# A change to a kernel

A Trainium2 kernel in raw Bass. Each change is traced through the code before it is run; then its result is given, and at the end why.

## The inputs

The reference program's inputs, by name, type and shape:

~~~text
x: float32 [1250, 1024]
src: int32 [20000]
dst: int32 [20000]
edge_type_8: int32 [20000]
L0_gnn_rms_w: float32 [1024]
L0_gnn_W_down: float32 [1024, 256]
L0_gnn_Wl: float32 [256, 256]
L0_gnn_Wr: float32 [256, 256]
L0_gnn_att: float32 [4, 64]
L0_gnn_W_up: float32 [256, 1024]
L1_gnn_W: float32 [1024, 1024]
L1_gnn_a: float32 [1, 2048]
L2_gnn_weight: float32 [8, 1024, 1024]
L2_gnn_root: float32 [1024, 1024]
L2_gnn_bias: float32 [1024]
L2_gnn_w_gate: float32 [2048, 1024]
L2_gnn_b_gate: float32 [1024]
L3_gnn_W: float32 [1024, 1024]
L3_gnn_b: float32 [1024]
~~~

## The kernel

This version passes the check below. Parts that the changes do not touch are left out, as marked.

~~~python
import concourse.bass as bass
from concourse import mybir
from contextlib import ExitStack
F32 = mybir.dt.float32
F32R = mybir.dt.float32r
F16 = mybir.dt.float16
I32 = mybir.dt.int32
ALU = mybir.AluOpType
ACT = mybir.ActivationFunctionType
AX = mybir.AxisListType
P = 128
N = 1250
D = 1024
E = 20000
NT = -(-N // P)
NP = NT * P
TAIL = N - (NT - 1) * P
KD = D // P
HALF = 512
R = 8
HID, H, DH = 256, 4, 64
HK = HID // P
EP = 125
EC = E // EP
G = 4
CH = EC // G
CE = G * P
# ... lines 28 to 31 left out
LN_EPS = 1e-5
class Phase(ExitStack):
    def __init__(self, nc):
        super().__init__()
        self.nc, self.sems = nc, []
        self.callback(self.clear)
    def sem(self, name):
        self.sems.append(self.nc.alloc_semaphore(name))
        return self.sems[-1]
    def clear(self):
        self.nc.clear_and_free_semaphores(self.sems)
        self.nc.all_engine_barrier()
class Count:
    def __init__(self, sem):
        self.sem, self.n = sem, 0
    def up(self, instruction, by=1):
        instruction.then_inc(self.sem, by)
        self.n += by
        return self.n
class LayerNormRelu:
    def __init__(self, ctx, nc, tag, ps, src_tiles=None):
        def sem(name):
            return ctx.sem(f"{tag}_{name}")
        def sb(name, shape, dt):
            return ctx.enter_context(nc.sbuf_tensor(f"{tag}_{name}", shape, dt))
        self.nc, self.ps = nc, ps
        self.h = sb("h", [P, 2, D], F32)
        self.hi = sb("hi", [P, 2, KD, P], F32R)
        self.lo = sb("lo", [P, 2, KD, P], F32R)
        self.h_ready = sem("h_ready")
# ... lines 62 to 68 left out
        for half in range(2):
# ... lines 70 to 75 left out
    def part_hi(self, act, b):
        for half in range(2):
            act.wait_ge(self.turned, 2 * b + half + 1)
            if b >= 2 and half == 0:
                act.wait_ge(self.used, b - 1)
            self.nc.scalar.activation(self.hi[:, b % 2, 4 * half:4 * half + 4, :].rearrange("p k n -> p (k n)"),
                                      self.ps[2 * (b % 2) + half][:, :], ACT.Copy).then_inc(self.hi_ready, 1)
    def part_lo(self, dve, b):
        for half in range(2):
            dve.wait_ge(self.hi_ready, 2 * b + half + 1)
            self.nc.vector.tensor_tensor(self.lo[:, b % 2, 4 * half:4 * half + 4, :].rearrange("p k n -> p (k n)"),
# ... lines 87 to 97 stand in the diff
                    last = self.nc.tensor.matmul(bank[:, 0:n], a[:, b % 2, k, :], w[:, k, c:c + n],
# ... lines 99 to 140 stand in the diff
            return ctx.sem(f"{tag}_{name}")
        self.nc, self.dram, self.width = nc, dram, width
        self.stage = ctx.enter_context(nc.sbuf_tensor(f"{tag}_stage", [P, 2, width], F32))
        self.hi = ctx.enter_context(nc.sbuf_tensor(f"{tag}_hi", [P, KD, width], F32R))
        self.lo = ctx.enter_context(nc.sbuf_tensor(f"{tag}_lo", [P, KD, width], F32R))
        self.loaded = [sem("loaded0"), sem("loaded1")]
        self.hi_out = sem("hi_out")
        self.lo_out = sem("lo_out")
    def load(self, sp):
        for k in range(KD):
            if k >= 2:
                sp.wait_ge(self.lo_out, k - 1)
            sp.dma_start(self.stage[:, k % 2, :], self.dram[k * P:(k + 1) * P, :]).then_inc(self.loaded[k % 2], 16)
    def part_hi(self, act, k):
        act.wait_ge(self.loaded[k % 2], 16 * (k // 2 + 1))
        self.nc.scalar.activation(self.hi[:, k, :], self.stage[:, k % 2, :], ACT.Copy).then_inc(self.hi_out, 1)
    def part_lo(self, dve, k):
        dve.wait_ge(self.hi_out, k + 1)
        self.nc.vector.tensor_tensor(self.lo[:, k, :], self.stage[:, k % 2, :], self.hi[:, k, :].bitcast(F32),
# ... lines 160 to 166 stand in the diff
        def sem(name):
# ... lines 168 to 174 stand in the diff
        wlr_hi, wlr_lo = sb("wlr_hi", [P, HK, 2 * HID], F32R), sb("wlr_lo", [P, HK, 2 * HID], F32R)
        att = sb("att", [P, HID])
        zero = sb("zero", [P, 6400])
        sumsq, meansq, rroot, rrms = sb("sumsq", [P, NT]), sb("meansq", [P, NT]), sb("rroot", [P, NT]), sb("rrms", [P, NT])
        sq = sb("sq", [P, D])
# ... lines 180 to 195 left out
        mult = [sb(f"mult{q}", [P, G]) for q in range(2)]
# ... lines 197 to 206 left out
        s_x = [sem(f"x_in{i}") for i in range(NT)]
        s_w, s_edges, s_rms = sem("w_in"), sem("edges_in"), sem("rms_in")
        s_xtail = sem("x_tail_zero")
        s_zero, s_cleared = sem("zero_ready"), [sem("pairs_cleared"), sem("typed_cleared")]
# ... lines 211 to 221 left out
        s_free, s_landed, s_begun = sem("gathered_read"), sem("puts_landed"), sem("gather_begun")
# ... lines 223 to 228 stand in the diff
            for b in range(NT):
                rows = P if b < NT - 1 else TAIL
                if b == NT - 1:
                    sp.wait_ge(s_xtail, 1)
# ... lines 233 to 246 stand in the diff
            nc.gpsimd.iota(slot_i[:, :], pattern=[[P, G]], base=0, channel_multiplier=1).then_inc(s_iota, 1)
            pool.wait_ge(s_cleared[0], 16 * (NP * NP * PAY // (P * 6400) + 1))
            pool.wait_ge(s_selfidx, 1)
            for b in range(NT):
                pool.wait_ge(s_self, b + 1)
                pool.indirect_dma_start(out=pairs[:, :], out_offset=bass.IndirectOffsetOnAxis(ap=self_idx[:, b:b + 1], axis=0),
                                        in_=self_pay[:, b, :], in_offset=None, compute_op=ALU.add).then_inc(s_put, 16)
# ... lines 254 to 257 left out
            def gather(i, u):
# ... lines 259 to 261 left out
                for j in range(G):
                    pool.indirect_dma_start(out=gl[u][:, j, :], out_offset=None, in_=xl_dram[:, :],
                                            in_offset=bass.IndirectOffsetOnAxis(ap=idx_s[u][:, j:j + 1], axis=0)).then_inc(s_gl[u], 16)
                    pool.indirect_dma_start(out=gr[u][:, j, :], out_offset=None, in_=xr_dram[:, :],
                                            in_offset=bass.IndirectOffsetOnAxis(ap=idx_d[u][:, j:j + 1], axis=0)).then_inc(s_gr[u], 16)
# ... lines 267 to 282 left out
            pool.wait_ge(s_put, CH * G * 16 + 16 * NT)
            pool.wait_ge(s_cleared[1], 16 * (R * NP * NP // (P * 6400) + 1))
        @block.scalar
        def _(act):
            for name, tile in (("src", src), ("dst", dst), ("edge_type_8", typ)):
                act.wait_ge(s_xtail, 2)
# ... lines 289 to 307 stand in the diff
                    act.wait_ge(ln.h_ready, b + 1)
                    nc.scalar.activation(sq[:, :], ln.h[:, b % 2, :], ACT.Square, accum_out=sumsq[:, b:b + 1]).then_inc(s_ss, 1)
                    ln.part_hi(act, b)
                    act.wait_ge(s_ms, b + 1)
                    nc.scalar.activation(rroot[:, b:b + 1], meansq[:, b:b + 1], ACT.Sqrt).then_inc(s_rr, 1)
                if b >= 1:
# ... lines 314 to 318 left out
                    nc.scalar.activation(xd[:, c % 2, :], ps[4][:, 0:HID], ACT.Copy, scale=rrms[:, c:c + 1]).then_inc(s_xd, 1)
# ... lines 320 to 338 left out
        def _(dve):
            chain = Count(s_chain)
            def link(ins):
                chain.up(ins)
                dve.wait_ge(s_chain, chain.n)
# ... lines 344 to 346 left out
                last = nc.vector.memset(tile[:, :], 0)
# ... lines 348 to 353 stand in the diff
                nc.vector.tensor_scalar(wd.stage[:, k % 2, :], wd.stage[:, k % 2, :], rms[:, k:k + 1], None, ALU.mult).then_inc(s_rms_done, 1)
# ... lines 355 to 361 stand in the diff
            nc.vector.tensor_copy(self_idx[:, :], node_f[:, :]).then_inc(s_selfidx, 1)
            link(nc.vector.tensor_copy(slot[:, :], slot_i[:, :]))
            link(nc.vector.tensor_scalar(live[:, :], slot[:, 0:1], float(EP), None, ALU.is_lt))
            link(nc.vector.tensor_scalar(spill[0][:, :], slot[:, :], float(NP * NP), None, ALU.add))
            link(nc.vector.tensor_scalar(spill[1][:, :], slot[:, :], float(R * NP * NP), None, ALU.add))
# ... lines 367 to 454 left out
        def _(pe):
# ... lines 456 to 480 left out
            with pe.Fori(0, CH) as i:
# ... lines 482 to 488 left out
                for q in range(2):
                    pe.wait_ge(s_eq, 2 * i + q + 3)
                    for j in range(G):
                        for g in range(G):
                            nc.tensor.matmul(ps[2 + q][:, j:j + 1], eq[q][:, g, j * P:(j + 1) * P],
# ... lines 494 to 500 stand in the diff
        def sem(name):
            return ctx.sem("p_" + name)
# ... lines 503 to 512 left out
        wu, wu_hi, wu_lo = sb("wu", [P, HK, D]), sb("wu_hi", [P, HK, D], F32R), sb("wu_lo", [P, HK, D], F32R)
        s_row = [sem("row_in0"), sem("row_in1")]
        s_w, s_whi, s_wlo = sem("wu_in"), sem("wu_hi_out"), sem("wu_lo_out")
        s_cnt, s_cntout = sem("cnt_ready"), [sem("cnt_out0"), sem("cnt_out1")]
        s_row_free = sem("row_read")
        s_chain, s_top, s_neg, s_exp, s_pc = sem("v_chain"), sem("top_ready"), sem("neg_ready"), sem("exp_ready"), sem("pc_ready")
# ... lines 519 to 525 stand in the diff
        CUTS = [(0, 4), (4, 4), (8, 2)]
        @block.sync
        def _(sp):
            sp.dma_start(wu[:, :, :], a["L0_gnn_W_up"].rearrange("(k p) n -> p k n", p=P)).then_inc(s_w, 16)
# ... lines 530 to 536 left out
            sp.wait_ge(s_cnt, NT)
# ... lines 538 to 553 stand in the diff
            def link(ins):
                chain.up(ins)
                dve.wait_ge(s_chain, chain.n)
            def up_add(b):
                dve.wait_ge(s_up, b + 1)
# ... lines 559 to 564 stand in the diff
                link(nc.vector.tensor_scalar_add(den[:, :].unsqueeze(2), sums[:, :, DH:DH + 1], 1e-16))
                link(nc.vector.reciprocal(iden[:, :], den[:, :]))
                nc.vector.tensor_tensor(agg[:, :].rearrange("p (h d) -> p h d", d=DH), sums[:, :, 0:DH],
                                        iden[:, :].unsqueeze(2).to_broadcast([P, H, DH]), ALU.mult).then_inc(s_norm, 1)
# ... lines 569 to 637 left out
        def _(pe):
# ... lines 639 to 671 left out
            for n in range(NT * H):
                turn_p(n)
                if n >= 1:
                    weigh(n - 1)
                    if n % H == 1 and n > H:
# ... lines 677 to 686 stand in the diff
        block = ctx.enter_context(nc.Block())
        @block.sync
        def _(sp):
            w.load(sp)
            f.sync(sp)
        @block.gpsimd
        def _(pool):
# ... lines 694 to 720 stand in the diff
            f.vector_end(dve)
# ... lines 722 to 734 stand in the diff
        self.make(ctx)
# ... lines 736 to 745 left out
    def scalar(self, act, b):
        pass
    def vector(self, dve, b):
# ... lines 749 to 755 stand in the diff
            def sem(name):
                return ctx.sem("a_" + name)
            self.vec = ctx.enter_context(nc.sbuf_tensor("a_vec", [P, 2 * D], F32))
            self.prod = ctx.enter_context(nc.sbuf_tensor("a_prod", [P, D], F32))
            self.vec_in, self.chain = sem("vec_in"), sem("v_chain")
        def sync(self, sp):
            sp.dma_start(self.vec[:, :], row_broadcast(a_row, 2 * D)).then_inc(self.vec_in, 16)
        def scalar(self, act, b):
            act.wait_ge(self.ln.used, b + 1)
            for n in range(2):
                last = nc.scalar.activation(h1[:, b, n * HALF:(n + 1) * HALF], self.bank(b, n)[:, :], ACT.Copy)
            last.then_inc(self.done, 1)
        def vector(self, dve, b):
            if b == 0:
                dve.wait_ge(self.vec_in, 16)
            dve.wait_ge(self.done, b + 1)
            for j, out in enumerate((al, ar)):
                if 2 * b + j > 0:
                    dve.wait_ge(self.chain, 2 * b + j)
                nc.vector.tensor_tensor_reduce(out=self.prod[:, :], in0=h1[:, b, :], in1=self.vec[:, j * D:(j + 1) * D], scale=1.0, scalar=0.0,
# ... lines 776 to 783 stand in the diff
        def sem(name):
            return ctx.sem("q_" + name)
# ... lines 786 to 792 left out
        neg, pos, en = sb("neg", [P, 2, D]), sb("pos", [P, 2, D]), sb("en", [P, 2, D])
        s_p = [sem(f"p_in{u}") for u in range(2)]
        s_deg, s_root, s_dinv = sem("deg_done"), sem("deg_root"), sem("dinv_ready")
# ... lines 796 to 802 stand in the diff
            for k in range(NT):
                sp.dma_start(p[:, k, :], t["counts"][k * P:(k + 1) * P, :]).then_inc(s_p[k // 5], 16)
            for b in range(NT):
# ... lines 806 to 811 stand in the diff
# ... lines 812 to 815 left out
            nc.scalar.activation(root[:, :], ps[3][:, 0:NT], ACT.Sqrt).then_inc(s_root, 1)
            for k in range(NT):
# ... lines 818 to 820 left out
                nc.scalar.activation(ex[:, k % 2, :], u2[:, k % 2, :], ACT.Exp, scale=-1.0).then_inc(s_ex, 1)
# ... lines 822 to 827 left out
        def _(dve):
            chain = Count(s_chain)
            def link(ins):
                chain.up(ins)
                dve.wait_ge(s_chain, chain.n)
# ... lines 833 to 846 left out
            def start(b):
# ... lines 848 to 855 left out
                for n in range(2):
                    last = nc.vector.tensor_scalar(pos[:, b % 2, n * HALF:(n + 1) * HALF], ps[2 * (b % 2) + n][:, :], irs[:, b:b + 1], 0.0, ALU.mult, ALU.max)
                last.then_inc(s_bank, 1)
            def end(b):
                dve.wait_ge(s_bank, b + 1)
# ... lines 861 to 866 stand in the diff
# ... lines 867 to 869 left out
        def _(pe):
# ... lines 871 to 881 left out
            for b in range(NT):
                if b >= 2:
                    pe.wait_ge(s_bank, b - 1)
                for k in range(NT):
# ... lines 886 to 888 left out
                    for n in range(2):
# ... lines 890 to 896 stand in the diff
                return ctx.sem("g_" + name)
            self.bias = ctx.enter_context(nc.sbuf_tensor("g_bias", [P, D], F32))
            self.z = ctx.enter_context(nc.sbuf_tensor("g_z", [P, 2, D], F32))
            self.bias_in, self.h_out, self.z_out = sem("bias_in"), [sem("h_out0"), sem("h_out1")], [sem("z_out0"), sem("z_out1")]
            self.h_hi, self.h_lo = sem("h16_hi"), sem("h16_lo")
        def sync(self, sp):
            sp.dma_start(self.bias[:, :], row_broadcast(a["L2_gnn_b_gate"], D)).then_inc(self.bias_in, 16)
            for b in range(NT + 1):
                if b < NT:
                    sp.wait_ge(self.ln.h_ready, b + 1)
                    sp.dma_start(t["h2"][b * P:(b + 1) * P, :], self.ln.h[:, b % 2, :]).then_inc(self.h_out[b % 2], 16)
                if b >= 1:
                    sp.wait_ge(self.done, b)
# ... lines 910 to 913 left out
        def gpsimd(self, pool):
            for b in range(NT):
                pool.wait_ge(self.ln.h_ready, b + 1)
                nc.gpsimd.tensor_copy(h16[:, 0, b, :], self.ln.h[:, b % 2, :]).then_inc(self.h_hi, 1)
                pool.wait_ge(self.h_hi, b + 1)
                nc.gpsimd.tensor_tensor(h16[:, 1, b, :], self.ln.h[:, b % 2, :], h16[:, 0, b, :], ALU.subtract).then_inc(self.h_lo, 1)
# ... lines 920 to 923 left out
        def vector(self, dve, b):
            if b == 0:
                dve.wait_ge(self.bias_in, 16)
            if b >= 2:
                dve.wait_ge(self.z_out[b % 2], 16 * (b // 2))
            dve.wait_ge(self.ln.used, b + 1)
# ... lines 930 to 937 stand in the diff
            self.bias_in = ctx.sem("o_bias_in")
        def sync(self, sp):
            sp.dma_start(self.bias[:, :], row_broadcast(a["L2_gnn_bias"], D)).then_inc(self.bias_in, 16)
        def vector(self, dve, b):
            if b == 0:
                dve.wait_ge(self.bias_in, 16)
            dve.wait_ge(self.ln.used, b + 1)
            for n in range(2):
                last = nc.vector.tensor_tensor(X[:, b, n * HALF:(n + 1) * HALF], self.bank(b, n)[:, :], self.bias[:, n * HALF:(n + 1) * HALF], ALU.add)
# ... lines 947 to 953 stand in the diff
            return ctx.enter_context(nc.sbuf_tensor("r_" + name, shape, dt))
        def sem(name):
            return ctx.sem("r_" + name)
# ... lines 957 to 962 left out
        w_hi, w_lo = sb("w_hi", [P, KD, D], F32R), sb("w_lo", [P, KD, D], F32R)
# ... lines 964 to 974 left out
        weight = a["L2_gnn_weight"]
        block = ctx.enter_context(nc.Block())
        @block.gpsimd
        def _(pool):
            def load(r, c, n, u, wait=True):
                c0, cw = DCH[c]
                if wait:
                    pool.wait_ge(s_cread, n - 1)
                    nc.gpsimd.sem_inc(s_begun, 1)
                src = table[bass.ds(r, 1)] if not isinstance(r, int) else table[r:r + 1]
                pool.dma_start(c16[u][:, :, 0:cw], src.rearrange("r p k n -> (r p) k n")[:, :, c0:c0 + cw]).then_inc(c_in[u], 16)
# ... lines 986 to 991 left out
        def _(sp):
            def load(r, k, wait=True):
                if wait:
                    sp.wait_ge(s_wlo, r * KD + (k - 1))
                w = weight[bass.ds(r, 1)] if not isinstance(r, int) else weight[r:r + 1]
                sp.dma_start(stage[:, k % 2, :], w.rearrange("r (k p) n -> k (r p) n", p=P)[k]).then_inc(w_in[k % 2], 16)
            for k in range(KD):
                load(0, k, k >= 2)
            with sp.Fori(1, R) as r:
                for k in range(KD):
                    load(r, k)
# ... lines 1003 to 1054 left out
        def _(pe):
# ... lines 1056 to 1094 left out
            def half(r, par):
# ... lines 1096 to 1101 left out
            body(1, 1, False)
# ... lines 1103 to 1109 stand in the diff
        def sem(name):
            return ctx.sem("z_" + name)
        w = Weights(ctx, nc, "zw", a["L2_gnn_w_gate"][0:D, :])
        hi, lo = sb("hi", [P, 2, KD, P], F32R), sb("lo", [P, 2, KD, P], F32R)
        th = sb("th", [P, 2, D])
        ins = {n: sb(n, [P, 2, D]) for n in ("zx", "h2", "x2")}
        arrived = [sem("in0"), sem("in1")]
        s_turn, s_hi, s_lo, s_mm, s_th, s_z, s_x, s_out = (sem(n) for n in (
            "turned", "hi_out", "lo_out", "product_done", "tanh_ready", "z_ready", "x_ready", "x_out"))
        s_chain = sem("v_chain")
        block = ctx.enter_context(nc.Block())
        @block.sync
        def _(sp):
            w.load(sp)
            for b in range(NT):
                if b >= 2:
                    sp.wait_ge(s_x, b - 1)
                for n in ins:
                    sp.dma_start(ins[n][:, b % 2, :], t[n][b * P:(b + 1) * P, :]).then_inc(arrived[b % 2], 16)
            for b in range(NT):
                sp.wait_ge(s_x, b + 1)
                sp.dma_start(t["x3"][b * P:(b + 1) * P, :], X[:, b, :]).then_inc(s_out, 16)
# ... lines 1132 to 1141 stand in the diff
                    nc.scalar.activation(hi[:, b % 2, 4 * n:4 * n + 4, :].rearrange("p k n -> p (k n)"), ps[2 * (b % 2) + n][:, :], ACT.Copy).then_inc(s_hi, 1)
                if b >= 2:
                    act.wait_ge(s_x, b - 1)
                nc.scalar.activation(th[:, b % 2, :], X[:, b, :], ACT.Tanh).then_inc(s_th, 1)
        @block.vector
        def _(dve):
            chain = Count(s_chain)
            def link(ins_):
                chain.up(ins_)
                dve.wait_ge(s_chain, chain.n)
            def lows(b):
                for n in range(2):
# ... lines 1154 to 1164 stand in the diff
                    zx, h2, x2 = (ins[n][:, u, :] for n in ("zx", "h2", "x2"))
                    dve.wait_ge(arrived[u], 48 * (c // 2 + 1))
                    dve.wait_ge(s_mm, c + 1)
                    for n in range(2):
                        cut = slice(n * HALF, (n + 1) * HALF)
                        last = nc.vector.tensor_tensor(zx[:, cut], ps[4 + 2 * u + n][:, :], zx[:, cut], ALU.add)
                    chain.up(last)
# ... lines 1172 to 1174 left out
                    link(nc.vector.tensor_tensor(th[:, u, :], th[:, u, :], h2, ALU.subtract))
# ... lines 1176 to 1181 stand in the diff
                for n in range(2):
                    if b >= 2:
                        pe.wait_ge(s_lo, 2 * (b - 2) + n + 1)
                    for k in range(4):
# ... lines 1186 to 1212 stand in the diff
        s_in, s_bias = [sem("w_in0"), sem("w_in1")], sem("bias_in")
        s_turn, s_hi, s_lo, s_done, s_chain = sem("w_turned"), sem("w_hi_out"), sem("w_lo_out"), sem("read"), sem("v_chain")
        block = ctx.enter_context(nc.Block())
        @block.sync
        def _(sp):
            for o in range(KD):
                if o >= 2:
                    sp.wait_ge(s_turn, 2 * (o - 1))
                sp.dma_start(stage[:, o % 2, :], a["L3_gnn_W"][o * P:(o + 1) * P, :]).then_inc(s_in[o % 2], 16)
# ... lines 1222 to 1228 stand in the diff
                nc.scalar.activation(w_hi[:, 4 * n:4 * n + 4, o * P:(o + 1) * P], ps[4 + g % 4][:, :].rearrange("p (k n) -> p k n", n=P), ACT.Copy).then_inc(s_hi, 1)
            for b in range(NT):
                act_h(nc, act, ln, X, st, b)
# ... lines 1232 to 1238 stand in the diff
                nc.vector.tensor_tensor(w_lo[:, 4 * n:4 * n + 4, o * P:(o + 1) * P], ps[4 + g % 4][:, :].rearrange("p (k n) -> p k n", n=P),
                                        w_hi[:, 4 * n:4 * n + 4, o * P:(o + 1) * P].bitcast(F32), ALU.subtract).then_inc(s_lo, 1)
# ... lines 1241 to 1272 left out
def spread_phase(nc, a, t, cst, X, ps, dinv, out):
    with Phase(nc) as ctx:
        def sb(name, shape, dt=F32):
            return ctx.enter_context(nc.sbuf_tensor("f_" + name, shape, dt))
        def sem(name):
            return ctx.sem("f_" + name)
# ... lines 1279 to 1283 left out
        s_x, s_mm, s_add, s_out = [sem("x_in0"), sem("x_in1")], sem("sums_done"), sem("x_added"), sem("out")
        block = ctx.enter_context(nc.Block())
        @block.gpsimd
        def _(pool):
            for k in range(NT):
                pool.dma_start(c[:, k, :], t["counts"][k * P:(k + 1) * P, :]).then_inc(s_c[k], 16)
        @block.scalar
        def _(act):
            for k in range(NT):
                nc.scalar.activation(y_hi[:, k, :], X[:, k, :], ACT.Copy).then_inc(s_hi, 1)
# ... lines 1294 to 1335 left out
        block = ctx.enter_context(nc.Block())
# ... lines 1337 to 1347 left out
        def _(dve):
            nc.vector.memset(cst["weigh"][:, 0:1], 1.0)
            nc.vector.memset(cst["weigh"][:, 1:2], 1.0 + LATER)
            nc.vector.memset(cst["weigh"][:, 2:3], LATER)
            nc.vector.memset(cst["ones"][:, :], 1.0)
            nc.vector.memset(cst["ones16"][:, :], 1.0)
def gnn_kernel(nc, a, out, stop=None):
    t = {"xl": nc.dram_tensor("t_xl", [NP, HID], F32, kind="Internal").ap(),
         "xr": nc.dram_tensor("t_xr", [NP, HID], F32, kind="Internal").ap(),
         "pairs": nc.dram_tensor("t_pairs", [NP * NP + CE, PAY], F32, kind="Internal").ap(),
         "typed": nc.dram_tensor("t_typed", [R * NP * NP + CE, 1], F32, kind="Internal").ap(),
         "counts": nc.dram_tensor("t_counts", [NP, NP], F32, kind="Internal").ap()}
    for n in ("x2", "x3", "h2", "zx"):
        t[n] = nc.dram_tensor("t_" + n, [NP, D], F32, kind="Internal").ap()
    with Phase(nc) as ctx:
        def sb(name, shape, dt=F32):
            return ctx.enter_context(nc.sbuf_tensor(name, shape, dt))
        ps = [ctx.enter_context(nc.psum_tensor(f"bank{i}", [P, HALF], F32)) for i in range(8)]
        cst = {"ident": sb("ident", [P, P]), "tri": sb("tri", [P, P], F16), "weigh": sb("weigh", [P, 4], F16),
               "ones": sb("ones", [P, 2]), "ones16": sb("ones16", [P, 2], F16)}
# ... lines 1368 to 1391 stand in the diff
def kernel(**inputs):
# ... lines 1393 to 1406 left out
~~~

## The check

Each version is built for the chip and then run in the instruction-level simulator with its race detector on. The run must end, and the outputs must be finite and agree with the reference within bounds. A version can fail by a data race, a semaphore race, a deadlock, NaN or inf, wrong values, a read of memory that it has not written, or a refusal by the build. The simulator fills memory that was never written with NaN and refuses most reads of bytes that still belong to an earlier tile.

## Change 1, to the kernel above

~~~diff
--- before.py
+++ after.py
@@ -87,11 +87,13 @@
                                          self.ps[2 * (b % 2) + half][:, :],
                                          self.hi[:, b % 2, 4 * half:4 * half + 4, :].rearrange("p k n -> p (k n)").bitcast(F32),
                                          ALU.subtract).then_inc(self.lo_ready, 1)
-    def product(self, pe, b, w_hi, w_lo, banks, width=D):
+    def product(self, pe, b, w_hi, w_lo, banks, width=D, w_ready=None):
         cuts = [(c, min(HALF, width - c)) for c in range(0, width, HALF)]
         for k in range(KD):
             if k % 4 == 0:
                 pe.wait_ge(self.lo_ready, 2 * b + k // 4 + 1)
+            if w_ready is not None and b == 0:
+                pe.wait_ge(w_ready, k + 1)
             for a, w, first, end in ((self.hi, w_hi, k == 0, False), (self.hi, w_lo, False, False),
                                      (self.lo, w_hi, False, k == KD - 1)):
                 for bank, (c, n) in zip(banks, cuts):
@@ -99,42 +101,35 @@
                                                  start=first, stop=end)
         last.then_inc(self.used, 1)
         return last
-def norm_stats(nc, ctx, tag):
-    def sb(name, shape, dt=F32):
-        return ctx.enter_context(nc.sbuf_tensor(f"{tag}_{name}", shape, dt))
-    s = {"parts": sb("parts", [P, NT, 2, 6]), "mv": sb("mv", [P, NT, 2]), "var": sb("var", [P, NT]),
-         "std": sb("std", [P, NT]), "rstd": sb("rstd", [P, NT]), "shift": sb("shift", [P, NT])}
-    for name in ("stat", "std_ready", "norm_ready"):
-        s["s_" + name] = ctx.sem(f"{tag}_{name}")
-    return s
-def dve_stats(nc, dve, X, s, wait_tile=None):
-    stat = Count(s["s_stat"])
-    for b in range(NT):
-        if wait_tile is not None:
-            wait_tile(b)
-        for half in range(2):
-            stat.up(nc.vector.bn_stats(s["parts"][:, b, half, :], X[:, b, half * HALF:(half + 1) * HALF]))
-    for b in range(NT):
-        dve.wait_ge(stat.sem, 2 * b + 2)
-        nc.vector.bn_aggr(s["mv"][:, b, :], s["parts"][:, b, :, :].rearrange("p a c -> p (a c)")).then_inc(stat.sem, 1)
-        stat.n += 1
-    dve.wait_ge(stat.sem, stat.n)
-    stat.up(nc.vector.tensor_scalar_add(s["var"][:, :], s["mv"][:, :, 1], LN_EPS))
-    dve.wait_ge(s["s_std_ready"], 1)
-    stat.up(nc.vector.reciprocal(s["rstd"][:, :], s["std"][:, :]))
-    dve.wait_ge(stat.sem, stat.n)
-    nc.vector.scalar_tensor_tensor(out=s["shift"][:, :], in0=s["mv"][:, :, 0], scalar=-1.0, in1=s["rstd"][:, :],
-                                   op0=ALU.mult, op1=ALU.mult).then_inc(s["s_norm_ready"], 1)
-STATS = 3 * NT + 1
-def act_std(nc, act, s):
-    act.wait_ge(s["s_stat"], STATS)
-    nc.scalar.activation(s["std"][:, :], s["var"][:, :], ACT.Sqrt).then_inc(s["s_std_ready"], 1)
-    act.wait_ge(s["s_norm_ready"], 1)
+class Norm:
+    def __init__(self, nc, sb):
+        self.nc = nc
+        self.parts, self.mv = sb("parts", [P, NT, 2, 6]), sb("mv", [P, NT, 2])
+        self.var, self.std = sb("var", [P, NT]), sb("std", [P, NT])
+        self.rstd, self.shift = sb("rstd", [P, NT]), sb("shift", [P, NT])
+    def begin(self, ctx, tag):
+        self.s_var, self.s_std = ctx.sem(tag + "_var"), ctx.sem(tag + "_std")
+        self.s_rstd, self.s_ready = ctx.sem(tag + "_rstd"), ctx.sem(tag + "_norm_ready")
+    def tile(self, X, b, link):
+        self.nc.vector.bn_stats(self.parts[:, b, 0, :], X[:, b, 0:HALF])
+        link(self.nc.vector.bn_stats(self.parts[:, b, 1, :], X[:, b, HALF:D]))
+        link(self.nc.vector.bn_aggr(self.mv[:, b, :], self.parts[:, b, :, :].rearrange("p a c -> p (a c)")))
+    def vector(self, dve):
+        self.nc.vector.tensor_scalar_add(self.var[:, :], self.mv[:, :, 1], LN_EPS).then_inc(self.s_var, 1)
+        dve.wait_ge(self.s_std, 1)
+        self.nc.vector.reciprocal(self.rstd[:, :], self.std[:, :]).then_inc(self.s_rstd, 1)
+        dve.wait_ge(self.s_rstd, 1)
+        self.nc.vector.scalar_tensor_tensor(out=self.shift[:, :], in0=self.mv[:, :, 0], scalar=-1.0, in1=self.rstd[:, :],
+                                            op0=ALU.mult, op1=ALU.mult).then_inc(self.s_ready, 1)
+    def scalar(self, act):
+        act.wait_ge(self.s_var, 1)
+        self.nc.scalar.activation(self.std[:, :], self.var[:, :], ACT.Sqrt).then_inc(self.s_std, 1)
+        act.wait_ge(self.s_ready, 1)
 def act_h(nc, act, ln, X, s, b):
     if b >= 2:
         act.wait_ge(ln.turned, 2 * (b - 2) + 2)
-    nc.scalar.activation(ln.h[:, b % 2, :], X[:, b, :], ACT.Relu, bias=s["shift"][:, b:b + 1],
-                         scale=s["rstd"][:, b:b + 1]).then_inc(ln.h_ready, 1)
+    nc.scalar.activation(ln.h[:, b % 2, :], X[:, b, :], ACT.Relu, bias=s.shift[:, b:b + 1],
+                         scale=s.rstd[:, b:b + 1]).then_inc(ln.h_ready, 1)
 class Weights:
     def __init__(self, ctx, nc, tag, dram, width=D):
         def sem(name):
@@ -160,7 +155,7 @@
                                      ALU.subtract).then_inc(self.lo_out, 1)
 def row_broadcast(dram_row, width):
     return dram_row.rearrange("(a n) -> a n", a=1).to_broadcast([P, width])
-def edge_phase(nc, a, t, cst, X, ps, keep):
+def edge_phase(nc, a, t, cst, X, ps, keep, st):
     with Phase(nc) as ctx:
         def sb(name, shape, dt=F32):
             return ctx.enter_context(nc.sbuf_tensor("e_" + name, shape, dt))
@@ -168,7 +163,7 @@
             return ctx.sem("e_" + name)
         ident, tri, ones_w = cst["ident"], cst["tri"], cst["weigh"]
         ln = LayerNormRelu(ctx, nc, "n0", ps)
-        st = norm_stats(nc, ctx, "s0")
+        st.begin(ctx, "s0")
         wd = Weights(ctx, nc, "wd", a["L0_gnn_W_down"], HID)
         rms = sb("rms", [P, KD])
         wlr = sb("wlr", [P, HK, 2 * HID])
@@ -223,6 +218,14 @@
         xl_dram, xr_dram, pairs, typed = t["xl"], t["xr"], t["pairs"], t["typed"]
         keep_xl, mult8, idx8 = keep["xl"], keep["mult8"], keep["idx8"]
         n_zero = [(pairs, NP * NP * PAY), (typed, R * NP * NP)]
+        def clear(eng, q):
+            tab, size = n_zero[q]
+            w = tab.shape[1]
+            flat = tab[0:size // w, :].rearrange("a b -> (a b)").rearrange("(c p n) -> c p n", p=P, n=6400)
+            for c in range(flat.shape[0]):
+                eng.dma_start(flat[c], zero[:, :]).then_inc(s_cleared[q], 16)
+            eng.dma_start(tab[size // w:size // w + CE, :].rearrange("(p n) w -> p (n w)", p=P),
+                          zero[:, 0:CE * w // P]).then_inc(s_cleared[q], 16)
         block = ctx.enter_context(nc.Block())
         @block.sync
         def _(sp):
@@ -233,14 +236,15 @@
                 sp.dma_start(X[0:rows, b, :], a["x"][b * P:b * P + rows, :]).then_inc(s_x[b], 16)
             with nc.allow_non_contiguous_dma(reason="1024 scales, one per partition and tile"):
                 sp.dma_start(rms[:, :], a["L0_gnn_rms_w"].rearrange("(k p) -> p k", p=P)).then_inc(s_rms, 16)
-            wd.load(sp)
             for j, w in enumerate(("L0_gnn_Wl", "L0_gnn_Wr")):
                 sp.dma_start(wlr[:, :, j * HID:(j + 1) * HID], a[w].rearrange("(k p) n -> p k n", p=P)).then_inc(s_w, 16)
             sp.dma_start(att[:, :], row_broadcast(a["L0_gnn_att"].rearrange("h d -> (h d)"), HID)).then_inc(s_w, 16)
+            wd.load(sp)
             for b in range(NT):
                 sp.wait_ge(s_xl, b + 1)
                 sp.dma_start(xl_dram[b * P:(b + 1) * P, :], xlr[:, b % 2, 0:HID]).then_inc(s_tab[b % 2], 16)
                 sp.dma_start(xr_dram[b * P:(b + 1) * P, :], xlr[:, b % 2, HID:2 * HID]).then_inc(s_tab[b % 2], 16)
+            clear(sp, 1)
         @block.gpsimd
         def _(pool):
             nc.gpsimd.iota(node_i[:, :], pattern=[[P, NT]], base=0, channel_multiplier=1).then_inc(s_iota, 1)
@@ -289,19 +293,15 @@
                 act.dma_start(tile[0:EP, 0:EC], a[name].rearrange("(p c) -> p c", c=EC)).then_inc(s_edges, 16)
             act.wait_ge(s_zero, 1)
             act.wait_ge(s_x[NT - 1], 16)
-            for (tab, size), s_zeroed in zip(n_zero, s_cleared):
-                tail = tab[size // tab.shape[1]:size // tab.shape[1] + CE, :].rearrange("(p n) w -> p (n w)", p=P)
-                act.dma_start(tail, zero[:, 0:CE * tab.shape[1] // P]).then_inc(s_zeroed, 16)
-                flat = tab[0:size // tab.shape[1], :].rearrange("a b -> (a b)").rearrange("(c p n) -> c p n", p=P, n=6400)
-                for c in range(flat.shape[0]):
-                    act.dma_start(flat[c], zero[:, :]).then_inc(s_zeroed, 16)
+            act.wait_ge(s_w, 48)
+            clear(act, 0)
             act.wait_ge(s_rms, 16)
             for k in range(KD):
                 act.wait_ge(s_rms_done, k + 1)
                 nc.scalar.activation(wd.hi[:, k, :], wd.stage[:, k % 2, :], ACT.Copy).then_inc(wd.hi_out, 1)
             act.wait_ge(s_w, 48)
             nc.scalar.activation(wlr_hi[:, :, :], wlr[:, :, :], ACT.Copy).then_inc(s_wl_hi, 1)
-            act_std(nc, act, st)
+            st.scalar(act)
             for b in range(NT + 1):
                 if b < NT:
                     act_h(nc, act, ln, X, st, b)
@@ -348,6 +348,9 @@
             link(last)
             nc.vector.sem_inc(s_xtail, 1)
             nc.vector.memset(zero[:, :], 0.0).then_inc(s_zero, 1)
+            for b in range(NT):
+                dve.wait_ge(s_x[b], 16)
+                st.tile(X, b, link)
             dve.wait_ge(s_rms, 16)
             for k in range(KD):
                 dve.wait_ge(wd.loaded[k % 2], 16 * (k // 2 + 1))
@@ -355,7 +358,7 @@
                 wd.part_lo(dve, k)
             dve.wait_ge(s_wl_hi, 1)
             nc.vector.tensor_tensor(wlr_lo[:, :, :], wlr[:, :, :], wlr_hi[:, :, :].bitcast(F32), ALU.subtract).then_inc(s_wl_lo, 1)
-            dve_stats(nc, dve, X, st, lambda b: dve.wait_ge(s_x[b], 16))
+            st.vector(dve)
             dve.wait_ge(s_iota, 2)
             link(nc.vector.tensor_copy(node_f[:, :], node_i[:, :]))
             link(nc.vector.tensor_scalar(node_f[:, :], node_f[:, :], float(NP + 1), None, ALU.mult))
@@ -494,7 +497,7 @@
                                              ones_w[:, (1 if g < j else 0):(2 if g < j else 1)], start=(g == 0), stop=False)
                         last = nc.tensor.matmul(ps[2 + q][:, j:j + 1], eqd[q][:, j, :], ones_w[:, 2:3], start=False, stop=True)
                     last.then_inc(s_mult, 1)
-def pair_phase(nc, a, t, cst, X, ps, keep):
+def pair_phase(nc, a, t, cst, X, ps, keep, st):
     with Phase(nc) as ctx:
         def sb(name, shape, dt=F32):
             return ctx.enter_context(nc.sbuf_tensor("p_" + name, shape, dt))
@@ -519,7 +522,6 @@
         s_turn, s_pT, s_head = sem("p_turned"), sem("pT_ready"), sem("head_done")
         s_norm, s_aggT, s_ahi, s_alo, s_up, s_xadd = (sem(n) for n in (
             "agg_normed", "agg_turned", "agg_hi_out", "agg_lo_out", "up_done", "x_added"))
-        s_typed = sem("typed_put")
         rows_dram, counts, typed = t["pairs"], t["counts"], t["typed"]
         keep_xl, mult8, idx8 = keep["xl"], keep["mult8"], keep["idx8"]
         block = ctx.enter_context(nc.Block())
@@ -538,16 +540,6 @@
             sp.dma_start(counts[(NT - 1) * P:NT * P, :], cnt[(NT - 1) % 2][:, :]).then_inc(s_cntout[(NT - 1) % 2], 16)
             for u in range(2):
                 sp.wait_ge(s_cntout[u], 16 * (NT // 2))
-        @block.gpsimd
-        def _(pool):
-            for c in range(CH):
-                if c >= 1:
-                    pool.wait_ge(s_typed, 16 * G * c)
-                for j in range(G):
-                    e = c * G + j
-                    pool.indirect_dma_start(out=typed[:, :], out_offset=bass.IndirectOffsetOnAxis(ap=idx8[:, e:e + 1], axis=0),
-                                            in_=mult8[:, e:e + 1], in_offset=None, compute_op=ALU.add).then_inc(s_typed, 16)
-            pool.wait_ge(s_typed, 16 * G * CH)
         @block.vector
         def _(dve):
             chain = Count(s_chain)
@@ -559,6 +551,8 @@
                 for n in range(2):
                     last = nc.vector.tensor_tensor(X[:, b, n * HALF:(n + 1) * HALF], X[:, b, n * HALF:(n + 1) * HALF], ps[6 + n][:, :], ALU.add)
                 last.then_inc(s_xadd, 1)
+                dve.wait_ge(s_xadd, b + 1)
+                st.tile(X, b, link)
             def finish(b):
                 dve.wait_ge(s_head, H * (b + 1))
                 sums = ps[4][:, 0:H * (DH + 2)].rearrange("p (h d) -> p h d", d=DH + 2)
@@ -677,10 +671,11 @@
                         turn_up(n // H - 1)
             weigh(NT * H - 1)
             turn_up(NT - 1)
-def product_phase(nc, a, t, cst, X, ps, tag, weight, finish):
+def product_phase(nc, a, t, cst, X, ps, st, tag, weight, finish, new_norm=True):
     with Phase(nc) as ctx:
         ln = LayerNormRelu(ctx, nc, tag, ps)
-        st = norm_stats(nc, ctx, tag + "s")
+        if new_norm:
+            st.begin(ctx, tag + "s")
         w = Weights(ctx, nc, tag + "w", weight)
         done = ctx.sem(tag + "_read")
         f = finish(ctx, ln, done)
@@ -694,27 +689,32 @@
             f.gpsimd(pool)
         @block.scalar
         def _(act):
-            w.part_hi(act, 0)
-            w.part_hi(act, 1)
-            act_std(nc, act, st)
-            for k in range(2, KD):
-                w.part_hi(act, k)
+            if new_norm:
+                st.scalar(act)
             for b in range(NT + 1):
                 if b < NT:
                     f.before_h(act, b)
                     act_h(nc, act, ln, X, st, b)
-                    ln.part_hi(act, b)
+                    if b == 0:
+                        for k in range(KD):
+                            w.part_hi(act, k)
+                            if k == 1:
+                                ln.part_hi(act, b)
+                    else:
+                        ln.part_hi(act, b)
                 if b >= 1:
                     f.scalar(act, b - 1)
         @block.vector
         def _(dve):
-            w.part_lo(dve, 0)
-            w.part_lo(dve, 1)
-            dve_stats(nc, dve, X, st)
-            for k in range(2, KD):
-                w.part_lo(dve, k)
+            if new_norm:
+                st.vector(dve)
             for b in range(NT + 1):
-                if b < NT:
+                if b == 0:
+                    for k in range(KD):
+                        w.part_lo(dve, k)
+                        if k == 1:
+                            ln.part_lo(dve, b)
+                elif b < NT:
                     ln.part_lo(dve, b)
                 if b >= 1:
                     f.vector(dve, b - 1)
@@ -722,13 +722,12 @@
         @block.tensor
         def _(pe):
             ln.turn(pe, cst["ident"][:, :], 0)
-            pe.wait_ge(w.lo_out, KD)
             for b in range(NT):
                 if b + 1 < NT:
                     ln.turn(pe, cst["ident"][:, :], b + 1)
                 if b >= 2:
                     pe.wait_ge(done, b - 1)
-                ln.product(pe, b, w.hi, w.lo, [ps[4 + 2 * (b % 2)], ps[5 + 2 * (b % 2)]])
+                ln.product(pe, b, w.hi, w.lo, [ps[4 + 2 * (b % 2)], ps[5 + 2 * (b % 2)]], w_ready=w.lo_out)
 class Finish:
     def __init__(self, nc, ctx, ln, done, ps, X):
         self.nc, self.ln, self.done, self.ps, self.X = nc, ln, done, ps, X
@@ -749,7 +748,7 @@
         pass
     def vector_end(self, dve):
         pass
-def attention_phase(nc, a, t, cst, X, ps, h1, al, ar):
+def attention_phase(nc, a, t, cst, X, ps, st, h1, al, ar):
     a_row = a["L1_gnn_a"].rearrange("a n -> (a n)")
     class F(Finish):
         def make(self, ctx):
@@ -776,8 +775,8 @@
                                                op0=ALU.mult, op1=ALU.add, accum_out=out[:, b:b + 1]).then_inc(self.chain, 1)
         def vector_end(self, dve):
             dve.wait_ge(self.chain, 2 * NT)
-    product_phase(nc, a, t, cst, X, ps, "a1", a["L1_gnn_W"], lambda ctx, ln, done: F(nc, ctx, ln, done, ps, X))
-def neighbour_phase(nc, a, t, cst, X, ps, h1, al, ar, dinv):
+    product_phase(nc, a, t, cst, X, ps, st, "a1", a["L1_gnn_W"], lambda ctx, ln, done: F(nc, ctx, ln, done, ps, X))
+def neighbour_phase(nc, a, t, cst, X, ps, st, h1, al, ar, dinv, keep):
     with Phase(nc) as ctx:
         def sb(name, shape, dt=F32):
             return ctx.enter_context(nc.sbuf_tensor("q_" + name, shape, dt))
@@ -796,7 +795,7 @@
         s_row, s_rowout = sem("al_turned"), sem("al_row_out")
         s_chain, s_u, s_ex, s_pr = sem("v_chain"), sem("u_ready"), sem("ex_ready"), sem("p_ready")
         s_agg, s_neg, s_en, s_x, s_out = sem("agg_done"), sem("neg_ready"), sem("exp_ready"), sem("x_ready"), sem("x_out")
-        s_bank = sem("banks_read")
+        s_bank, s_typed = sem("banks_read"), sem("typed_put")
         block = ctx.enter_context(nc.Block())
         @block.sync
         def _(sp):
@@ -806,6 +805,16 @@
                 sp.wait_ge(s_x, b + 1)
                 sp.dma_start(t["x2"][b * P:(b + 1) * P, :], X[:, b, :]).then_inc(s_out, 16)
             sp.wait_ge(s_out, 16 * NT)
+        @block.gpsimd
+        def _(pool):
+            for c in range(CH):
+                if c >= 1:
+                    pool.wait_ge(s_typed, 16 * G * c)
+                for j in range(G):
+                    e = c * G + j
+                    pool.indirect_dma_start(out=t["typed"][:, :], out_offset=bass.IndirectOffsetOnAxis(ap=keep["idx8"][:, e:e + 1], axis=0),
+                                            in_=keep["mult8"][:, e:e + 1], in_offset=None, compute_op=ALU.add).then_inc(s_typed, 16)
+            pool.wait_ge(s_typed, 16 * G * CH)
         @block.scalar
         def _(act):
             for c in range(3):
@@ -861,6 +870,8 @@
                 link(nc.vector.tensor_tensor(X[:, b, :], X[:, b, :], pos[:, b % 2, :], ALU.add))
                 dve.wait_ge(s_en, b + 1)
                 nc.vector.scalar_tensor_tensor(out=X[:, b, :], in0=en[:, b % 2, :], scalar=-1.0, in1=X[:, b, :], op0=ALU.add, op1=ALU.add).then_inc(s_x, 1)
+                dve.wait_ge(s_x, b + 1)
+                st.tile(X, b, link)
             for b in range(NT):
                 start(b)
                 if b >= 1:
@@ -890,7 +901,7 @@
                         nc.tensor.matmul(ps[2 * (b % 2) + n][:, :], p[:, k, b * P:(b + 1) * P], h1[:, k, n * HALF:(n + 1) * HALF], start=first, stop=end)
                     last = nc.tensor.matmul(ps[6 + b % 2][:, 0:1], p[:, k, b * P:(b + 1) * P], ones[:, 0:1], start=first, stop=end)
                 last.then_inc(s_agg, 1)
-def gate_x_phase(nc, a, t, cst, X, ps, h16):
+def gate_x_phase(nc, a, t, cst, X, ps, st, h16):
     class F(Finish):
         def make(self, ctx):
             def sem(name):
@@ -930,8 +941,8 @@
             for n in range(2):
                 last = nc.vector.tensor_tensor(self.z[:, b % 2, n * HALF:(n + 1) * HALF], self.bank(b, n)[:, :], self.bias[:, n * HALF:(n + 1) * HALF], ALU.add)
             last.then_inc(self.done, 1)
-    product_phase(nc, a, t, cst, X, ps, "g2", a["L2_gnn_w_gate"][D:2 * D, :], lambda ctx, ln, done: F(nc, ctx, ln, done, ps, X))
-def root_phase(nc, a, t, cst, X, ps):
+    product_phase(nc, a, t, cst, X, ps, st, "g2", a["L2_gnn_w_gate"][D:2 * D, :], lambda ctx, ln, done: F(nc, ctx, ln, done, ps, X))
+def root_phase(nc, a, t, cst, X, ps, st):
     class F(Finish):
         def make(self, ctx):
             self.bias = ctx.enter_context(nc.sbuf_tensor("o_bias", [P, D], F32))
@@ -947,7 +958,7 @@
             last.then_inc(self.done, 1)
         def vector_end(self, dve):
             dve.wait_ge(self.done, NT)
-    product_phase(nc, a, t, cst, X, ps, "o2", a["L2_gnn_root"], lambda ctx, ln, done: F(nc, ctx, ln, done, ps, X))
+    product_phase(nc, a, t, cst, X, ps, st, "o2", a["L2_gnn_root"], lambda ctx, ln, done: F(nc, ctx, ln, done, ps, X), new_norm=False)
 def relation_phase(nc, a, t, cst, X, ps, h16):
     with Phase(nc) as ctx:
         def sb(name, shape, dt=F32):
@@ -1103,7 +1114,7 @@
             with pe.Fori(1, R // 2) as i:
                 body(2 * i, 0, False)
                 body(2 * i + 1, 1, False)
-def gate_phase(nc, a, t, cst, X, ps):
+def gate_phase(nc, a, t, cst, X, ps, st):
     with Phase(nc) as ctx:
         def sb(name, shape, dt=F32):
             return ctx.enter_context(nc.sbuf_tensor("z_" + name, shape, dt))
@@ -1132,10 +1143,13 @@
             sp.wait_ge(s_out, 16 * NT)
         @block.scalar
         def _(act):
-            for k in range(KD):
-                w.part_hi(act, k)
-            for b in range(NT):
+            for b in range(NT):
+                if b == 1:
+                    for k in range(2, KD):
+                        w.part_hi(act, k)
                 for n in range(2):
+                    if b == 0:
+                        w.part_hi(act, n)
                     act.wait_ge(s_turn, 2 * b + n + 1)
                     if b >= 2 and n == 0:
                         act.wait_ge(s_mm, b - 1)
@@ -1154,11 +1168,15 @@
                     dve.wait_ge(s_hi, 2 * b + n + 1)
                     nc.vector.tensor_tensor(lo[:, b % 2, 4 * n:4 * n + 4, :].rearrange("p k n -> p (k n)"), ps[2 * (b % 2) + n][:, :],
                                             hi[:, b % 2, 4 * n:4 * n + 4, :].rearrange("p k n -> p (k n)").bitcast(F32), ALU.subtract).then_inc(s_lo, 1)
-            for k in range(KD):
-                w.part_lo(dve, k)
             for b in range(NT + 1):
+                if b == 0:
+                    w.part_lo(dve, 0)
+                    w.part_lo(dve, 1)
                 if b < NT:
                     lows(b)
+                if b == 0:
+                    for k in range(2, KD):
+                        w.part_lo(dve, k)
                 if b >= 1:
                     c = b - 1
                     u = c % 2
@@ -1176,6 +1194,8 @@
                     link(nc.vector.tensor_tensor(th[:, u, :], th[:, u, :], zx, ALU.mult))
                     link(nc.vector.tensor_tensor(x2, x2, h2, ALU.add))
                     nc.vector.tensor_tensor(X[:, c, :], x2, th[:, u, :], ALU.add).then_inc(s_x, 1)
+                    dve.wait_ge(s_x, b)
+                    st.tile(X, c, link)
         @block.tensor
         def _(pe):
             def turn(b):
@@ -1186,27 +1206,28 @@
                         last = nc.tensor.transpose(ps[2 * (b % 2) + n][:, k * P:(k + 1) * P], X[:, b, (4 * n + k) * P:(4 * n + k + 1) * P], cst["ident"][:, :])
                     last.then_inc(s_turn, 1)
             turn(0)
-            pe.wait_ge(w.lo_out, KD)
             for b in range(NT):
                 if b + 1 < NT:
                     turn(b + 1)
                 if b >= 2:
                     pe.wait_ge(s_z, b - 1)
                 for k in range(KD):
+                    if b == 0:
+                        pe.wait_ge(w.lo_out, k + 1)
                     if k % 4 == 0:
                         pe.wait_ge(s_lo, 2 * b + k // 4 + 1)
                     for x_, w_, f, e in ((hi, w.hi, k == 0, False), (hi, w.lo, False, False), (lo, w.hi, False, k == KD - 1)):
                         for n in range(2):
                             last = nc.tensor.matmul(ps[4 + 2 * (b % 2) + n][:, :], x_[:, b % 2, k, :], w_[:, k, n * HALF:(n + 1) * HALF], start=f, stop=e)
                 last.then_inc(s_mm, 1)
-def linear_phase(nc, a, t, cst, X, ps, dinv):
+def linear_phase(nc, a, t, cst, X, ps, st, dinv):
     with Phase(nc) as ctx:
         def sb(name, shape, dt=F32):
             return ctx.enter_context(nc.sbuf_tensor("l_" + name, shape, dt))
         def sem(name):
             return ctx.sem("l_" + name)
         ln = LayerNormRelu(ctx, nc, "l3", ps)
-        st = norm_stats(nc, ctx, "l3s")
+        st.begin(ctx, "l3s")
         stage = sb("stage", [P, 2, D])
         w_hi, w_lo = sb("w_hi", [P, KD, D], F32R), sb("w_lo", [P, KD, D], F32R)
         bias = sb("bias", [P, D])
@@ -1222,7 +1243,7 @@
             sp.dma_start(bias[:, :], row_broadcast(a["L3_gnn_b"], D)).then_inc(s_bias, 16)
         @block.scalar
         def _(act):
-            act_std(nc, act, st)
+            st.scalar(act)
             for g in range(2 * KD):
                 o, n = g // 2, g % 2
                 act.wait_ge(s_turn, g + 1)
@@ -1232,7 +1253,7 @@
                 ln.part_hi(act, b)
         @block.vector
         def _(dve):
-            dve_stats(nc, dve, X, st)
+            st.vector(dve)
             for g in range(2 * KD):
                 o, n = g // 2, g % 2
                 dve.wait_ge(s_hi, g + 1)
@@ -1368,24 +1389,25 @@
         X = sb("x", [P, NT, D])
         al, ar, dinv = sb("al", [P, NT]), sb("ar", [P, NT]), sb("dinv", [P, NT])
         constants(nc, cst)
-        phases = 0
+        st = Norm(nc, sb)
+        keep = {"mult8": sb("mult8", [P, EC]), "idx8": sb("idx8", [P, EC], I32)}
         with ExitStack() as part:
             def keep_sb(name, shape, dt=F32):
                 return part.enter_context(nc.sbuf_tensor(name, shape, dt))
-            keep = {"xl": keep_sb("keep_xl", [P, NT, H, DH + 2]), "mult8": keep_sb("mult8", [P, EC]), "idx8": keep_sb("idx8", [P, EC], I32)}
-            edge_phase(nc, a, t, cst, X, ps, keep)
-            pair_phase(nc, a, t, cst, X, ps, keep)
+            keep["xl"] = keep_sb("keep_xl", [P, NT, H, DH + 2])
+            edge_phase(nc, a, t, cst, X, ps, keep, st)
+            pair_phase(nc, a, t, cst, X, ps, keep, st)
         with ExitStack() as part:
             h1 = part.enter_context(nc.sbuf_tensor("h1", [P, NT, D], F32))
-            attention_phase(nc, a, t, cst, X, ps, h1, al, ar)
-            neighbour_phase(nc, a, t, cst, X, ps, h1, al, ar, dinv)
+            attention_phase(nc, a, t, cst, X, ps, st, h1, al, ar)
+            neighbour_phase(nc, a, t, cst, X, ps, st, h1, al, ar, dinv, keep)
         with ExitStack() as part:
             h16 = part.enter_context(nc.sbuf_tensor("h16", [P, 2, NT, D], F16))
-            gate_x_phase(nc, a, t, cst, X, ps, h16)
-            root_phase(nc, a, t, cst, X, ps)
+            gate_x_phase(nc, a, t, cst, X, ps, st, h16)
+            root_phase(nc, a, t, cst, X, ps, st)
             relation_phase(nc, a, t, cst, X, ps, h16)
-        gate_phase(nc, a, t, cst, X, ps)
-        linear_phase(nc, a, t, cst, X, ps, dinv)
+        gate_phase(nc, a, t, cst, X, ps, st)
+        linear_phase(nc, a, t, cst, X, ps, st, dinv)
         spread_phase(nc, a, t, cst, X, ps, dinv, out)
 _INS = ["x", "src", "dst", "edge_type_8", "L0_gnn_rms_w", "L0_gnn_W_down", "L0_gnn_Wl", "L0_gnn_Wr", "L0_gnn_att", "L0_gnn_W_up",
         "L1_gnn_W", "L1_gnn_a", "L2_gnn_weight", "L2_gnn_root", "L2_gnn_bias", "L2_gnn_w_gate", "L2_gnn_b_gate", "L3_gnn_W", "L3_gnn_b"]
~~~

### Trace

1. Hunks in order.
- `product` gains `w_ready`, a wait on PE at b == 0.
- `norm_stats`, `dve_stats`, `act_std` become class `Norm`: buffers `parts`, `mv`, `var`, `std`, `rstd`, `shift`; semaphores made per phase in `begin`; `act_h` uses attributes.
- `edge_phase`: `clear(eng, q)` is added; `wd.load(sp)` moves behind `wlr` and `att`; `clear(sp, 1)` goes to the end of SP, `clear(act, 0)` behind `s_w` 48; tile statistics precede the scale loop on DVE.
- `pair_phase`: the typed puts leave; `st.tile` joins `up_add`.
- `product_phase`: weights split after `act_h(0)`; `new_norm`; `w.lo_out` waited per k.
- `neighbour_phase`: typed puts on Pool; `st.tile` in `end`.
- Root passes `new_norm=False`.
- `gate_phase`: weights interleaved, `st.tile` after `s_x`.
- Linear uses `st`. The top level holds `st`, `mult8`, `idx8` throughout.

2. `Norm.tile`: is the first `bn_stats` finished when `bn_aggr` reads both halves? Only the second carries an increment, through `link`, which then waits on `s_chain`. The Trainium skill's ScalarE/VectorE queue statement is strict FIFO, and its DRAIN account has the next op starting only after the pipe empties. The second's completion is thus behind the first's. The two write `parts[:, b, 0]` and `parts[:, b, 1]`, disjoint. `bn_aggr` is linked too, so `mv` has landed before anything follows. Each `link` raises `chain.n` by one at the moment of issue, so counts agree.

3. `Norm.vector` and `scalar`: `var` goes out with `s_var`; ACT waits 1, writes `std`, raises `s_std`; DVE waits 1, writes `rstd`, raises and waits `s_rstd`, writes `shift`, raises `s_ready`; ACT waits. ACT then reads `rstd` and `shift`. Each value has one incrementer, and `begin` takes new semaphores through `ctx.sem`, cleared by `Phase.clear`. A dependency cycle would need ACT to wait first on something later on DVE. In edge, DVE reaches `st.vector` after `s_wl_hi`, which ACT raises before `st.scalar`. In product and linear both stand first. No cycle.

4. Who fills `mv` before each `st.vector`? Edge: ten tiles in the same block, each after `s_x[b]`. Attention: `up_add` in pair, after `dve.wait_ge(s_xadd, b + 1)`. Gate_x: `end(b)` in neighbour, after `s_x` b + 1. Linear: gate phase, `dve.wait_ge(s_x, b)` with c = b - 1, so the value is c + 1: at b = 1 it is 1, at b = 10 it is 10. Attention writes `h1`, gate_x writes `z`; neither printed body changes X before its norm is used. The call sites of `up_add` are left out, but the old code needed all ten to update X. Root uses the `rstd` and `shift` of gate_x: X is unchanged between them, since root writes X only in its finish. Does root's own write X[:, b] precede a read of X by `act_h(b)`? The finish waits `ln.used` b + 1, which needs h of tile b. In order.

5. Edge clearing. Sizes: typed is 8 * 1280 * 1280 = 13107200; over 819200 that is 16 chunks plus the tail, 17 * 16 = 272, matching Pool's `16 * (R * NP * NP // (P * 6400) + 1)`. Pairs gives 2 * PAY + 1, also matching. Tail of typed: 512 rows as 128 x 4 against `zero[:, 0:4]`. Shapes agree.
Does SP read `zero` before it is written? SP has no `s_zero` wait. It waits `s_xl` 10 first; the weights and products behind `s_xl` need `wd.part_lo` and ACT work that come after DVE's `memset(zero)` and ACT's `wait_ge(s_zero, 1)`. The chain orders it. The landing is awaited by Pool before the phase closes, so later typed puts are ordered by the barrier.

6. Edge deadlock question: ACT now waits `s_w` 48 before the clears and the scale loop. SP issues the two `wlr` loads and `att` (3 * 16 = 48) before `wd.load`, whose k = 2 waits `lo_out` 1. Those three wait for nothing but SP's X loads, held by `s_xtail` 1, raised by DVE early. Under the old SP order, that ACT wait would have closed a cycle; the move of `wd.load` opens it. DVE's new tile loop waits all X loads, also independent of ACT: `s_x[9]` needs only `s_xtail` 1. The edge lists on ACT precede in the same manner as before, after `s_xtail` 2, which DVE raises before the tiles.

7. `product_phase`, first trip. ACT: norm, `act_h(0)`, w 0, w 1, `ln.part_hi(0)` (turned 1, 2), w 2..7, then `act_h(1)`. DVE: norm, w 0, w 1, `ln.part_lo(0)`, w 2..7. PE: turn 0, turn 1 (needs `h_ready` 2, which comes after w 7 on ACT). Do the weights need PE beyond turn 0? No: load k waits `lo_out` k - 1, raised by DVE. So turn 1 goes ahead, then product 0 waits `lo_ready` 1 and 2, and `lo_out` 1..8. DVE raises `lo_out` in k order, and `hi_out` k + 1 is waited before it, so `w_hi` is covered too. For b = 1..9 the weights are all in since PE passed 8. ACT at b = 1 reaches `f.scalar(act, 0)`, waiting `used` 1: PE's product 0 needs turn 1, already fed. Tile 9 follows the old pattern.

8. `gate_phase`, first trip. ACT: w 0, turn 1, hi; w 1, turn 2, hi; tanh 0; at b = 1, w 2..7, then tile 1. DVE: w 0, w 1, `lows(0)`, w 2..7, then `lows(1)`, which needs `s_hi` 4. ACT's w 2 follows tanh 0, which waits for nothing. No cycle. PE waits `lo_out` k + 1 at b == 0 before each k. At b = 10 DVE runs only c = 9.

9. Moved puts. Pool in neighbour reads `idx8` and `mult8`, now allocated at the top level and filled in edge. Per chunk the waits are 64 * c; the last is 64 * CH. Within a chunk four DMAs share a semaphore, but only the full sum is waited. The accumulate warning is met by waiting between chunks; uniqueness inside a chunk rests on the edge phase's spill rows, unchanged. Is typed read before neighbour ends? Its printed use in pair was only the removed block; `relation_phase` comes later. `s_typed` is declared beside `s_bank`. Whether an omitted line of pair still names it cannot be seen.

10. Space. Persistent growth: 640 + 640 for the two edge lists, and 480 + 80 + 160 for the norm buffers, 2000 bytes in phases that had none of them. Neighbour's printed part: X 40960, h1 40960, three work buffers 24576. Relation: X 40960, h16 40960, weights 65536. The rest of both is left out, so no total can be formed; the growth is small. Edge does not grow.

11. Weighing. No fault is established. The riskiest new access is SP's read of `zero` without its own wait, closed by `sp.wait_ge(s_xl, b + 1)` and the chain behind it; the new order of weights is closed by `pe.wait_ge(w_ready, k + 1)`. What remains is space in relation or neighbour and left-out lines. The forecast is that the version should pass.

Verdict before the run: it passes the check (chance of passing: 83 in 100).

### Result

The version passed the check.

## Why change 1 passed

A near version deadlocked:

~~~text
DeadlockException: Deadlock detected!
simulate(): machine quiescent with 17 timeline(s) still parked — deadlock:
  core 0 I-111: parked on SemWait { wait: SyncWait { sync_type: semaphore, id: 113, ant_name: Some("wd_lo_out"), wait_mode: sem_ge_imm, wait_value: Some(1), wait_reg: None }, receive_overhead_ns: 0 }
  core 0 I-1395: parked on SemWait { wait: SyncWait { sync_type: semaphore, id: 113, ant_name: Some("wd_lo_out"), wait_mode: sem_ge_imm, wait_value: Some(8), wait_reg: None }, receive_overhead_ns: 12 }
[cut]
~~~

From that version to this one:

~~~diff
--- before.py
+++ after.py
@@ -237,8 +237,8 @@
             with nc.allow_non_contiguous_dma(reason="1024 scales, one per partition and tile"):
                 sp.dma_start(rms[:, :], a["L0_gnn_rms_w"].rearrange("(k p) -> p k", p=P)).then_inc(s_rms, 16)
-            wd.load(sp)
             for j, w in enumerate(("L0_gnn_Wl", "L0_gnn_Wr")):
                 sp.dma_start(wlr[:, :, j * HID:(j + 1) * HID], a[w].rearrange("(k p) n -> p k n", p=P)).then_inc(s_w, 16)
             sp.dma_start(att[:, :], row_broadcast(a["L0_gnn_att"].rearrange("h d -> (h d)"), HID)).then_inc(s_w, 16)
+            wd.load(sp)
             for b in range(NT):
                 sp.wait_ge(s_xl, b + 1)
~~~

The change makes ACT wait earlier. `act.wait_ge(s_w, 48)` now stands before `clear(act, 0)` and before the loop that writes `wd.hi`. The three DMAs that raise `s_w` (3 × 16 = 48) are issued by SP, so nothing in front of them on SP may need that loop.

`wd.load` does need it. At k = 2 it runs `sp.wait_ge(self.lo_out, k - 1)`, that is 1. DVE raises `lo_out` in `wd.part_lo`, after waiting for `hi_out`, which ACT raises in the loop behind its `s_w` wait. The passing version puts `wd.load(sp)` after the `att` load, so `s_w` reaches 48 without ACT.

The near version issues `wd.load(sp)` first and closes the ring SP, ACT, DVE, SP. I-111, parked on `wd_lo_out` at 1, is likely SP's k = 2 wait. I-1395, parked at 8 = KD, is likely a consumer of all the weights, downstream. ACT's own wait is not among the printed lines.

The original kernel also had `wd.load` first. It was protected because its only printed ACT wait on `s_w` stood after the scale loop. The deciding rule is queue order: a queue that blocks on a wait issues nothing behind it. The message confirms the parked waits.

On a chip. No chip run of this version is shown, and a pass in the simulator leaves that open.

The trace in hindsight. The forecast was right. Step 6 decided it: it named the ring under the old SP order and the move that opens it, and the near run shows that ring.

Step 2 is false in "only after the pipe empties": the VectorE page adds that a next op which is not held starts earlier, and that the DRAIN is no data-visibility fence. The `link` wait, with the second `bn_stats` between the first and `bn_aggr`, carries that close. The recounted numbers hold: 272, 48, 2000 bytes, 64 per chunk.

Steps 4, 5, 7 and 9 rest partly on left-out lines: the `up_add` calls, the producer of `s_xl`, `turn`, and the slot indices. The pass settles the space doubt and any leftover `s_typed` name.

To carry over. When a wait is moved ahead of work on one engine, list what the semaphore's producer queue must get through before its increments, and check that none of it waits on the work now held back.
